# A change to a kernel

A Trainium2 kernel in raw Bass. Each change is traced through the code before it is run; then its result is given, and at the end why.

## The inputs

From the reference program:

~~~python
kernel_name = 'mk_conv_attn_hybrid_d2_conv_nhwc256_r4_432037'
~~~

The reference program's inputs, by name, type and shape:

~~~text
x: float32 [4, 16, 16, 64]
L0_conv_offset_w: float32 [3, 3, 64, 27]
L0_conv_offset_b: float32 [1, 1, 1, 27]
L0_conv_dcn_weight: float32 [64, 64, 3, 3]
L1_attn_w_qkv: float32 [768, 64]
L1_attn_w_out: float32 [64, 256]
L1_attn_b_out: float32 [64]
L1_attn_w1: float32 [256, 64]
L1_attn_wv: float32 [256, 64]
L1_attn_w2: float32 [64, 256]
L1_attn_ln1_g: float32 [64]
L1_attn_ln1_b: float32 [64]
L1_attn_ln2_g: float32 [64]
L1_attn_ln2_b: float32 [64]
L1_ffn_U_i: float32 [64, 64]
L1_ffn_V_i: float32 [64, 64]
L1_ffn_b_i: float32 [64]
L1_ffn_U_f: float32 [64, 64]
L1_ffn_V_f: float32 [64, 64]
L1_ffn_b_f: float32 [64]
L1_ffn_U_c: float32 [64, 64]
L1_ffn_V_c: float32 [64, 64]
L1_ffn_b_c: float32 [64]
L1_ffn_U_o: float32 [64, 64]
L1_ffn_V_o: float32 [64, 64]
L1_ffn_b_o: float32 [64]
~~~

## The kernel

This version passes the check below. Parts that the changes do not touch are left out, as marked.

~~~python
from contextlib import ExitStack
import numpy as np
import concourse.bass as bass
from concourse import mybir
F32 = mybir.dt.float32
BF16 = mybir.dt.bfloat16
ALU = mybir.AluOpType
ACT = mybir.ActivationFunctionType
AX = mybir.AxisListType
P = 128
B, SIDE, C = 4, 16, 64
N = SIDE * SIDE
TAPS = 9
OFFS = 3 * TAPS
OFFS2 = 2 * OFFS
ZC = TAPS * C // 2
HALVES = N // P
NHEADS, HD = 8, 32
HG = NHEADS * HD // P
HPG = NHEADS // HG
DFF = 256
FT = DFF // P
TT = 32
NT = N // TT
STEPS = TT
HC = C // 2
RING = 2 * STEPS
HATS_AT = 3
BATCH = 3
TOKENS_AT = (4, 7, 10)
CHANNELS_AT = (5, 8, 11)
KEYS_AT = (4, 7, 10)
VALUES_AT = (6, 9)
SLOTS = 2 * BATCH
TURNS = 3
UNIT_RING = 4
FIRST = -9
EXP_SHIFT = 20.0
HEADS = (11, 19)
FIRST_TILE_FROM = 18
PROJECT = 18
SUMMED = 21
WIDEN = 20
GELU = 20
PROJECTED = 19
GATED = 22
PRODUCT = 23
NARROW = 24
NARROWED = 26
STATS = (21, 26, 28)
AGGR = (22, 26, 29)
CENTRED = (24, 27)
SCALED = (25, 28, 30)
CELL_INPUT = 30
CELL_READY = 31
LEAD = 32
OUT_LAG = 2
GN_EPS = LN_EPS = 1e-5
COLS_LOAD = 4608
COLS_GROUPS = 4096
NS_STEP = 780
NS_FILL = 54
MOST = 3 * 512
COLS_EARLY = 512
NS_SCORES, NS_TURN, NS_WEIGH, NS_QUERIES = 570, 300, 320, 580
NS_PROJECT, NS_WIDEN, NS_NARROW, NS_INPUT, NS_PRELOAD, NS_STATES = 430, 545, 420, 140, 600, 210
K_ID, K_PAIR = 0, P
K_BASE = K_PAIR + P
K_GRID = K_BASE + HALVES * TAPS * 2
K_MASK = K_GRID + SIDE
K_END = K_MASK
CW_OW, CW_OB = 0, TAPS * OFFS2
CW_END = CW_OB + 1
AW_QKV, AW_OUT, AW_W1, AW_WV = 0, 768, 768 + HG * C, 768 + HG * C + DFF
AW_W2 = AW_WV + DFF
AW_BO = AW_W2 + FT * C
AW_END = AW_BO + 1
LW_V, LW_U, LW_END = 0, 3 * C, 6 * C
VEC_BO, VEC_G1, VEC_B1, VEC_G2, VEC_B2 = range(5)
def hybrid_kernel(nc, x_fm2, x_fm, conv_w, dcn_w, attn_w, lstm_w, vecs, consts, out):
    ctx = ExitStack()
    with ctx:
        def sb(name, shape, dt=F32):
            return ctx.enter_context(nc.sbuf_tensor(name, shape, dt))
        def bank(name):
            return ctx.enter_context(nc.psum_tensor(name, [P, 512], F32))
        def sem(name):
            return ctx.enter_context(nc.semaphore(name))
        X2 = sb("X2", [P, 2, N])
        X = sb("X", [C, B, N])
        CW = sb("CW", [P, CW_END])
        DW = sb("DW", [P, 2, TAPS * C])
        AW = sb("AW", [P, AW_END])
        LW = sb("LW", [C + 1, LW_END])
        VEC = sb("VEC", [P, 5, C])
        K = sb("K", [P, K_END])
# ... lines 97 to 100 left out
        OW = CW[:, CW_OW:CW_OB].rearrange("p (t o) -> p t o", t=TAPS)
        OB = CW[0:OFFS2, CW_OB:CW_OB + 1]
# ... lines 103 to 108 left out
        XN = sb("XN", [P, 2, SIDE + 2, SIDE + 2])
        XC = sb("XC", [P, 2, N])
        OM = sb("OM", [OFFS2, 2, N])
        POS = sb("POS", [P, 2, B, TAPS, HALVES])
        MK = sb("MK", [P, B, TAPS, HALVES])
        HAT = sb("HAT", [P, 2, B, TAPS, HALVES, SIDE])
        A = sb("A", [P, SLOTS, HALVES, N])
        AT = sb("AT", [P, SLOTS, 2, HALVES, P])
        Z = sb("Z", [P, 2, B, TAPS, C])
        T0F = sb("T0F", [C, B, N])
        T0 = sb("T0", [P, NT, C])
        st0 = sb("st0", [P, B, HALVES, 6])
        mv0 = sb("mv0", [P, B, HALVES, 2])
        rs0 = sb("rs0", [P, B, HALVES])
        T0T = sb("T0T", [P, B, HALVES, C])
        YT = sb("YT", [P, B, HALVES, 2, C])
        Y = sb("Y", [P, NT, C])
        YB = sb("YB", [P, NT, C])
        TB = sb("TB", [P, NT, C])
        YF = sb("YF", [P, B, N])
        KF = sb("KF", [P, HG, B, N])
        V = sb("V", [P, B, HALVES, NHEADS * HD])
        QS = sb("QS", [P, HG, B, TT])
        nmax = sb("nmax", [P, UNIT_RING])
        rinv = sb("rinv", [P, UNIT_RING])
        E = sb("E", [P, UNIT_RING, N])
        ET = sb("ET", [P, 2, HALVES, P])
        O = sb("O", [P, HG, TT, B])
        AY = sb("AY", [P, P])
        R1 = sb("R1", [P, C])
        R2 = sb("R2", [P, C])
        X1 = sb("X1", [P, C])
        GE = sb("GE", [P, FT, P])
        FF = sb("FF", [P, FT, P])
        st = sb("st", [P, 3, 6])
        mv = sb("mv", [P, 3, 2])
        rs = sb("rs", [P, 3, 1])
        half_neg = sb("half_neg", [P, NT])
        T1 = sb("T1", [P, NT, C])
        LN3 = sb("LN3", [P, C])
        XT = sb("XT", [C + 1, NT, TT, B])
        VW = sb("VW", [P, 3, C])
        UW = sb("UW", [C + 1, 3, C])
        H = sb("H", [P, RING, B])
        SU = sb("SU", [C, B, 3])
        TO = sb("TO", [C, B])
        OUT = sb("OUT", [P, 2, C])
        FB = sb("FB", [P, 512], BF16)
# ... lines 157 to 160 left out
        b_cv = banks[4:6]
        b_x, b_y, b_k = banks[3], banks[6], banks[7]
        b_c0, b_c1, b_cs, b_s0, b_s1, b_et, b_pv, b_t = banks
        b_cell = [b_c0, b_c1]
        b_s = [b_s0, b_s1]
        b_s_first = [b_s1, b_c1, b_et]
        b_et_first, b_pv_first, b_pv_last = b_cs, b_c0, b_et
        CS = b_cs[C:P, 0:3 * B].rearrange("p (b q) -> p b q", q=3)
        TC = b_cs[C:P, 3 * B:4 * B]
        GT = b_cs[0:C, 0:3 * B].rearrange("p (b q) -> p b q", q=3)
        ld_x, ld_x1, ld_cw, ld_dw, ld_aw, ld_lw, ld_k, ld_v, zeroed, fb_zero, cs_zero = (sem(n) for n in (
            "ld_x", "ld_x1", "ld_cw", "ld_dw", "ld_aw", "ld_lw", "ld_k", "ld_v", "zeroed", "fb_zero", "cs_zero"))
        v_link = sem("v_link")
        p_link = sem("p_link")
        gn_sent, gn_avg, gn_var, gn_rs, xn_done, xc_done = (sem(n) for n in (
            "gn_sent", "gn_avg", "gn_var", "gn_rs", "xn_done", "xc_done"))
        om_mm, om_low, om_sb, omt_done, mask_act, dist, hat_abs, hat_act = (sem(n) for n in (
            "om_mm", "om_low", "om_sb", "omt_done", "mask_act", "dist", "hat_abs", "hat_act"))
        z_mm, z_sb, a_done, at_mm, at_sb, cv_mm, t0f_done = (sem(n) for n in (
            "z_mm", "z_sb", "a_done", "at_mm", "at_sb", "cv_mm", "t0f_done"))
        t0_mm, t0_sb, ln0_st, ln0_mv, ln0_rs, y_done, yt_mm, yf_done = (sem(n) for n in (
            "t0_mm", "t0_sb", "ln0_st", "ln0_mv", "ln0_rs", "y_done", "yt_mm", "yf_done"))
        t0_moved, y_moved, e_first = sem("t0_moved"), sem("y_moved"), sem("e_first")
        k_mm, k_sb, v_mm, v_sb, yb_done = (sem(n) for n in ("k_mm", "k_sb", "v_mm", "v_sb", "yb_done"))
        q_mm, q_done, s_mm, s_max, e_done, e_inv, e_norm, et_mm, et_sb, pv_mm, o_done = (sem(n) for n in (
            "q_mm", "q_done", "s_mm", "s_max", "e_done", "e_inv", "e_norm", "et_mm", "et_sb", "pv_mm", "o_done"))
        yf_mm, o_early = sem("yf_mm"), sem("o_early")
        y_mm, r_done, ay_done, h_mm, ge_done, ff_done, ff_mm, t_mv, t_rs, t1_done, ln3_done, xt_mm, xt_done = (
            sem(n) for n in ("y_mm", "r_done", "ay_done", "h_mm", "ge_done", "ff_done", "ff_mm", "t_mv",
                             "t_rs", "t1_done", "ln3_done", "xt_mm", "xt_done"))
        centred, x1_done = sem("centred"), sem("x1_done")
        s_neg, gated = sem("s_neg"), sem("gated")
        st_done = sem("st_done")
        tp_link = sem("tp_link")
        lw_done, ig_mm, o_mm, gates, o_gate, u_done, cell, tanh_c, h_done = (sem(n) for n in (
            "lw_done", "ig_mm", "o_mm", "gates", "o_gate", "u_done", "cell", "tanh_c", "h_done"))
        out_mm, out_add, stored = (sem(n) for n in ("out_mm", "out_add", "stored"))
        block = ctx.enter_context(nc.Block())
        GROUPS = [(b, k) for b in range(B) for k in range(TAPS)]
        UNITS = [(hg, b) for hg in range(HG) for b in range(B)]
        NU = len(UNITS)
        LAST = NT * STEPS
        def start(m):
            return m * STEPS - LEAD
        def at(g):
            return [(m, g - start(m)) for m in range(NT) if (FIRST if m else FIRST_TILE_FROM) <= g - start(m) < LEAD]
        def leaving(g):
            m, o = divmod(g - OUT_LAG, STEPS)
            return m - 1 if o == 0 and 1 <= m <= NT else None
        SCORES_AT = [-3] + [2 * u - 1 for u in range(1, NU)]
        EXP_AT = [2 * u for u in range(NU)]
        SUM_AT = [2 * u + 1 for u in range(NU)]
        TURN_AT = [2 * u + 2 for u in range(NU)]
        TURNED_AT = [2 * u + 3 for u in range(NU)]
        WEIGH_AT = [2 * u + 4 for u in range(NU)]
        def queries_at(m):
            return -6 if m == 1 else -9
        EVERY = range(start(0) + FIRST_TILE_FROM, LAST + OUT_LAG + 2)
        def unit(m, u):
            return UNITS[u] if m else (u % HG, u // HG)
        def score_bank(m, u):
            return b_s[u % 2] if m else b_s_first[u % 3]
        def sum_of(m, u):
            return score_bank(m, u)[:, N:N + 1]
        def normalised_on_pool(n):
            return n if n <= NU - 2 else max(NU, n) - 2
        def queries_ready(m):
            return B + m
        def gate_out(m, gate, rows, cols):
            half, place = ((0, 0), (0, P), (C, 0))[gate]
            return b_cell[m % 2][half + rows.start:half + rows.stop, place + cols.start:place + cols.stop]
        @block.sync
        def _(sp):
# ... lines 234 to 238 left out
            for b in range(B):
                sp.wait_ge(t0_sb, b + 1)
                for q in range(P // TT):
                    sp.dma_start(T0[b:P:B, q::P // TT, :], T0T[TT * q:TT * (q + 1), b, :, :]).then_inc(t0_moved, 16)
                sp.wait_ge(y_done, b + 1)
                for q in range(P // TT):
                    sp.dma_start(Y[b:P:B, q::P // TT, :], YT[TT * q:TT * (q + 1), b, :, 0, :]).then_inc(y_moved, 16)
            for m in range(NT):
                sp.wait_ge(out_add, m + 1)
# ... lines 248 to 252 left out
        def _(pool):
            def link(ins, n=[0]):
                n[0] += 1
                ins.then_inc(p_link, 1)
                pool.wait_ge(p_link, n[0])
            nc.gpsimd.memset(XN[:], 0.0).then_inc(zeroed, 1)
# ... lines 259 to 264 left out
            pool.wait_ge(gn_var, 1)
            link(nc.gpsimd.tensor_scalar(gvar[:], gvar[:], GN_EPS, None, ALU.add))
            nc.gpsimd.tensor_tensor(grs[:, :, 0], gvar[:, :, 0], half_neg[:, 0:2], ALU.pow).then_inc(gn_rs, 1)
            pool.wait_ge(ld_lw, 16)
            for g, s in ((0, 0.5), (1, 1.0), (2, 0.5)):
                nc.gpsimd.tensor_scalar(VW[0:C, g, :], LW[0:C, LW_V + C * g:LW_V + C * (g + 1)], 0.5 * s, None,
                                        ALU.mult).then_inc(lw_done, 1)
                nc.gpsimd.tensor_scalar(UW[:, g, :], LW[:, LW_U + C * g:LW_U + C * (g + 1)], s, None,
                                        ALU.mult).then_inc(lw_done, 1)
            def first_root(b):
                pool.wait_ge(ln0_mv, b + 1)
                link(nc.gpsimd.tensor_scalar(rs0[:, b, :], mv0[:, b, :, 1], LN_EPS, None, ALU.add))
                nc.gpsimd.tensor_tensor(rs0[:, b, :], rs0[:, b, :], half_neg[:, 0:HALVES], ALU.pow).then_inc(ln0_rs, 1)
            def residuals():
                pool.wait_ge(ld_v, 16)
                pool.wait_ge(y_moved, 16 * B * P // TT)
                nc.gpsimd.tensor_tensor(YB[:], Y[:], VEC[:, VEC_BO:VEC_BO + 1, :].to_broadcast([P, NT, C]),
                                        ALU.add).then_inc(yb_done, 1)
                pool.wait_ge(t0_moved, 16 * B * P // TT)
                nc.gpsimd.tensor_tensor(TB[:], T0[:], VEC[:, VEC_B2:VEC_B2 + 1, :].to_broadcast([P, NT, C]),
                                        ALU.add).then_inc(yb_done, 1)
            def inverse_root(m, j):
                i = 3 * m + j + 1
                pool.wait_ge(t_mv, i)
                nc.gpsimd.tensor_scalar(rs[:, j, :], mv[:, j, 1:2], LN_EPS, None, ALU.add).then_inc(tp_link, 1)
                pool.wait_ge(tp_link, i)
                nc.gpsimd.tensor_tensor(rs[:, j, :], rs[:, j, :], half_neg[:, 0:1], ALU.pow).then_inc(t_rs, 1)
            def normalised(m, u):
                i = NU * m + u
                pool.wait_ge(e_inv, i + 1)
                r = i % UNIT_RING
                nc.gpsimd.tensor_scalar(E[:, r, :], E[:, r, :], rinv[:, r:r + 1], 1.0, ALU.mult, ALU.mult
                                        ).then_inc(e_norm, 1)
# ... lines 298 to 309 left out
        def _(pe):
            def fill(cols, idle):
                while cols >= 128:
                    n = min(cols, 512)
                    nc.tensor.matmul(idle[:, 0:n], FB[:, 0:P], FB[:, 0:n], start=True, stop=True)
                    cols -= n
# ... lines 316 to 319 left out
            nc.tensor.matmul(b_misc[:, 0:4], pair, gme[:].rearrange("p j s -> p (j s)"),
                             start=True, stop=True).then_inc(gn_avg, 1)
            fill(COLS_GROUPS, banks[7])
            pe.wait_ge(ld_cw, 16)
# ... lines 324 to 330 left out
            def z(i):
                b, pt = divmod(i, 2)
                if i >= 3:
                    pe.wait_ge(z_sb, 2 * (i - 2))
                for m in range(2):
                    nc.tensor.matmul(b_z[2 * (i % 3) + m][:, 0:ZC],
                                     XC[:, b // 2, P * pt:P * (pt + 1)], DW[:, b % 2, ZC * m:ZC * (m + 1)],
                                     start=True, stop=True).then_inc(z_mm, 1)
            pe.wait_ge(ld_dw, 16)
            pe.wait_ge(xc_done, 2)
# ... lines 341 to 364 left out
            def gather(g):
                b, k = GROUPS[g]
                pe.wait_ge(at_sb, g + 1)
                if k == 0 and b >= 2:
                    pe.wait_ge(t0f_done, 2 * (b - 1))
                for pt in range(2):
                    mm = nc.tensor.matmul(b_cv[b % 2][C * pt:C * (pt + 1), 0:N], Z[:, pt, b, k, :],
                                          AT[:, g % SLOTS, pt, :, :], start=(k == 0), stop=(k == TAPS - 1))
                mm.then_inc(cv_mm, 1)
            def tokens(b):
                pe.wait_ge(t0f_done, 2 * (b + 1))
                if b == 0:
                    pe.wait_ge(z_sb, 4 * B)
                else:
                    pe.wait_ge(yf_done, b)
                for h in range(HALVES):
                    mm = nc.tensor.transpose(b_x[:, C * h:C * (h + 1)], T0F[:, b, P * h:P * (h + 1)], ident[0:C, 0:C])
                mm.then_inc(t0_mm, 1)
            def channels(b):
                pe.wait_ge(y_done, b + 1)
                for h in range(HALVES):
                    mm = nc.tensor.transpose(b_x[:, P * h:P * (h + 1)], YT[:, b, h, :, :].rearrange("p d c -> p (d c)"),
                                             ident)
                mm.then_inc(yt_mm, 1)
            def keys_queries(b):
# ... lines 390 to 395 left out
                for hg in range(HG):
                    r = slice(C * hg, C * (hg + 1))
                    nc.tensor.matmul((b_y, b_k)[hg][:, 0:N], AW[r, AW_QKV + 256 + P * hg:AW_QKV + 256 + P * (hg + 1)],
                                     YF[r, b, :], start=True, stop=True).then_inc(k_mm, 1)
                for hg in range(HG):
                    if b == B - 1:
# ... lines 402 to 408 left out
            def values(b):
                pe.wait_ge(k_sb, 2 * (b + 1))
                pe.wait_ge(q_done, b + 1)
                for h in range(HALVES):
                    r = slice(C * h, C * (h + 1))
                    mm = nc.tensor.matmul((b_y, b_k)[h][:, 0:256], YF[r, b, P * h:P * (h + 1)],
                                          AW[r, AW_QKV + 512:AW_QKV + 768], start=True, stop=True)
                mm.then_inc(v_mm, 1)
            def queries(m):
                pe.wait_ge(et_sb, NU * m)
                pe.wait_ge(r_done, 2 * m - 1)
                for hg in range(HG):
                    mm = nc.tensor.matmul(b_et[:, P * hg:P * (hg + 1)], AW[0:C, AW_QKV + P * hg:AW_QKV + P * (hg + 1)],
                                          YF[0:C, :, TT * m:TT * (m + 1)], start=True, stop=True)
                mm.then_inc(q_mm, 1)
            def scores(m, u):
                hg, b = unit(m, u)
                i = NU * m + u
                if m == 0:
                    pe.wait_ge(k_sb, 2 * (b + 1))
                    pe.wait_ge(q_done, b + 1)
                elif u == 0:
                    pe.wait_ge(q_done, queries_ready(m))
                if i == 0:
                    pe.wait_ge(t0f_done, 2 * (B - 1))
# ... lines 434 to 445 left out
            def turn_probs(m, u):
                i = NU * m + u
                if m >= 1 and u == 0:
                    pe.wait_ge(q_done, queries_ready(m))
                elif i >= 1:
                    pe.wait_ge(et_sb, i)
# ... lines 452 to 538 left out
            def project(m, hg):
                pe.wait_ge(o_done, HG * m + hg + 1)
                mm = nc.tensor.matmul(b_et[:, 0:C], O[:, hg, :, :].rearrange("p t b -> p (t b)"),
                                      AW[:, AW_OUT + C * hg:AW_OUT + C * (hg + 1)], start=(hg == 0), stop=(hg == HG - 1),
                                      skip_group_check=True)
                if hg == HG - 1:
                    mm.then_inc(y_mm, 1)
            def widen(m, part):
                dst = (b_t, b_pv)[part]
                pe.wait_ge(ay_done, m + 1)
                for j in range(FT):
                    w = AW_W1 + P * (FT * part + j)
                    mm = nc.tensor.matmul(dst[:, P * j:P * (j + 1)], AW[:, w:w + P], AY[:], start=True, stop=True)
                mm.then_inc(h_mm, 1)
            def narrow(m):
                pe.wait_ge(ff_done, m + 1)
                for j in range(FT):
                    mm = nc.tensor.matmul(b_t[:, 0:C], FF[:, j, :], AW[:, AW_W2 + C * j:AW_W2 + C * (j + 1)],
                                          start=(j == 0), stop=(j == FT - 1))
                mm.then_inc(ff_mm, 1)
            def turn_input(m):
                pe.wait_ge(ln3_done, m + 1)
                nc.tensor.transpose(b_t[0:C, 0:P], LN3[:], ident).then_inc(xt_mm, 1)
            def turn_states(m):
                pe.wait_ge(h_done, STEPS * (m + 1))
                pe.wait_ge(xt_done, min(m + 2, NT))
                r = slice(STEPS * (m % 2), STEPS * (m % 2) + STEPS)
                nc.tensor.transpose(b_t[:, 0:C], H[0:C, r, :].rearrange("p s b -> p (s b)"), ident[0:C, 0:C]
                                    ).then_inc(out_mm, 1)
            def preload(m):
                pe.wait_ge(xt_done, m + 1)
                if m >= 2:
                    pe.wait_ge(gates, STEPS * (m - 1))
                    pe.wait_ge(o_gate, STEPS * (m - 1))
                else:
                    pe.wait_ge(lw_done, 6)
                    pe.wait_ge(zeroed, 7)
                for gate in range(3):
                    nc.tensor.matmul(gate_out(m, gate, slice(0, C), slice(0, P)), UW[:, gate, :],
                                     XT[:, m, :, :].rearrange("p s b -> p (s b)"), start=(gate != 1), stop=True,
                                     skip_group_check=True)
            def planned(g):
                ns = 0
                for m, o in at(g):
                    ns += NS_QUERIES * (o == queries_at(m)) + NS_SCORES * (o in SCORES_AT) + NS_WEIGH * (o in WEIGH_AT)
                    ns += NS_TURN * (o in TURN_AT) + NS_PROJECT * (o in (PROJECT, PROJECT + 1)) + NS_PROJECT // 2 * (o == PROJECT + 2)
                    ns += NS_WIDEN * (o in (WIDEN, WIDEN + 1)) + NS_NARROW * (o == NARROW)
                    ns += NS_INPUT * (o == CELL_INPUT) + NS_PRELOAD * (o == CELL_READY)
                return ns + NS_STATES * (leaving(g) is not None)
# ... lines 588 to 616 left out
            def gate_sums(m, s, gate):
                for r in (slice(0, HC), slice(HC, C)):
                    mm = nc.tensor.matmul(gate_out(m, gate, r, slice(B * s, B * (s + 1))), VW[0:C, gate, r],
                                          H[0:C, (STEPS * m + s - 1) % RING, :], start=False, stop=True,
                                          skip_group_check=True)
                return mm
            for g in EVERY:
                if 0 <= g < LAST:
# ... lines 625 to 629 left out
                    idle = b_cell[(m + 1) % 2]
                    cols = min(P * ((NS_STEP - planned(g)) // NS_FILL), MOST)
                    if g == LAST - 1:
                        cols = 0
# ... lines 634 to 639 left out
        def _(act):
            act.dma_start(K[:], consts).then_inc(ld_k, 16)
            act.dma_start(X[:], x_fm).then_inc(ld_x1, 16)
            act.dma_start(LW[:], lstm_w).then_inc(ld_lw, 16)
            nc.scalar.preload_act_table(ACT.Sigmoid)
            act.wait_ge(gn_rs, 1)
            act.wait_ge(xn_done, 2)
# ... lines 647 to 649 left out
            def z_out(i):
                b, pt = divmod(i, 2)
                for m in range(2):
                    act.wait_ge(z_mm, 2 * i + m + 1)
                    nc.scalar.copy(Z[:, pt, b, :, :].rearrange("p k f -> p (k f)")[:, ZC * m:ZC * (m + 1)],
                                   b_z[2 * (i % 3) + m][:, 0:ZC]).then_inc(z_sb, 1)
            act.wait_ge(om_mm, 1)
            for j in range(2):
                nc.scalar.activation(OM[:, j, :], b_om[0:OFFS2, N * j:N * (j + 1)], ACT.Identity, bias=OB
                                     ).then_inc(om_low, 1)
            z_out(0)
            act.wait_ge(omt_done, 1)
            for i in range(4):
                j, h = divmod(i, 2)
                src = b_omt[:, OFFS2 * i:OFFS2 * (i + 1)].rearrange("p (b o) -> p b o", b=2)[:, :, 18:27]
                nc.scalar.activation(MK[:, 2 * j:2 * j + 2, :, h], src, ACT.Tanh, scale=0.5).then_inc(mask_act, 1)
            def hats_abs(b):
                v = HAT[:, :, b, :, :, :].rearrange("p d k h v -> p d (k h v)")
                act.wait_ge(dist, b + 1)
                nc.scalar.activation(v, v, ACT.Abs).then_inc(hat_abs, 1)
            def hats_relu(b):
                v = HAT[:, :, b, :, :, :].rearrange("p d k h v -> p d (k h v)")
                act.wait_ge(hat_abs, b + 1)
                nc.scalar.activation(v, v, ACT.Relu, bias=1.0, scale=-1.0).then_inc(hat_act, 1)
            z_out(1)
            z_out(2)
# ... lines 676 to 679 left out
            def tokens_out(b):
                act.wait_ge(t0_mm, b + 1)
                act.wait_ge(ln0_st, b + 1)
                nc.scalar.copy(T0T[:, b, :, :].rearrange("p h c -> p (h c)"), b_x[:, 0:P]).then_inc(t0_sb, 1)
            def channels_out(b):
                act.wait_ge(yt_mm, b + 1)
                nc.scalar.copy(YF[:, b, :], b_x[:, 0:N]).then_inc(yf_done, 1)
            def keys_out(b):
                for hg in range(HG if b < B - 1 else 1):
                    act.wait_ge(k_mm, 2 * b + hg + 1)
                    if hg == 0 and b < B - 1:
                        act.wait_ge(q_done, b + 1)
                    nc.scalar.copy(KF[:, hg, b, :], (b_y, b_k)[hg][:, 0:N]).then_inc(k_sb, 1)
            def values_out(b):
                act.wait_ge(v_mm, b + 1)
                for h in range(HALVES if b < B - 2 else 1):
                    nc.scalar.copy(V[:, b, h, :], (b_y, b_k)[h][:, 0:256]).then_inc(v_sb, 1)
            def exponents(m, u):
                i = NU * m + u
                act.wait_ge(s_max, i + 1)
                if i >= UNIT_RING:
                    act.wait_ge(et_mm, i - UNIT_RING + 1)
                r = i % UNIT_RING
                nc.scalar.activation(E[:, r, :], score_bank(m, u)[:, 0:N], ACT.Sigmoid, bias=nmax[:, r:r + 1],
                                     accum_out=sum_of(m, u)).then_inc(e_done, 1)
            def turned(m, u):
                i = NU * m + u
                act.wait_ge(et_mm, i + 1)
                if i >= 2:
                    act.wait_ge(pv_mm, i - 1)
                nc.scalar.copy(ET[:, i % 2, :, :].rearrange("p h q -> p (h q)"), (b_et if m else b_et_first)[:, 0:N]
                               ).then_inc(et_sb, 1)
            for g, (b, k) in enumerate(GROUPS):
                if k == HATS_AT and b + 1 < B:
                    hats_abs(b + 1)
                if k == HATS_AT + 2 and b + 1 < B:
                    hats_relu(b + 1)
                act.wait_ge(at_mm, g + 1)
                if g >= SLOTS:
                    act.wait_ge(cv_mm, g - SLOTS + 1)
                nc.scalar.copy(AT[:, g % SLOTS, :, :, :].rearrange("p a h q -> p (a h q)"), b_at[g % TURNS][:]
                               ).then_inc(at_sb, 1)
                j = g // BATCH
                if g % BATCH == BATCH - 1:
                    if j in TOKENS_AT:
                        tokens_out(TOKENS_AT.index(j))
                    if j in CHANNELS_AT:
                        channels_out(CHANNELS_AT.index(j))
                    if j in VALUES_AT:
                        values_out(VALUES_AT.index(j))
                    if j - 1 in KEYS_AT[:-1]:
                        keys_out(KEYS_AT.index(j - 1))
            keys_out(2)
            tokens_out(3)
            exponents(0, 0)
            exponents(0, 1)
            values_out(2)
            channels_out(3)
            keys_out(3)
            exponents(0, 2)
            turned(0, 0)
            turned(0, 1)
            exponents(0, 3)
            values_out(3)
            turned(0, 2)
            for u in range(4, NU):
                exponents(0, u)
                turned(0, u - 1)
            turned(0, NU - 1)
            def queries_out(m):
                act.wait_ge(q_mm, B + m)
                act.wait_ge(s_mm, NU * m)
                nc.scalar.mul(QS[:].rearrange("p g b t -> p (g b t)"), b_et[:, 0:2 * P], HD ** -0.5).then_inc(q_done, 1)
            def gelu(m):
                act.wait_ge(h_mm, 2 * m + 1)
                ge = GE[:].rearrange("p j q -> p (j q)")
                nc.scalar.activation(ge, b_t[:, 0:FT * P], ACT.Erf, scale=2 ** -0.5).then_inc(ge_done, 1)
            act.wait_ge(zeroed, 7)
            for g in EVERY:
                if 0 <= g < LAST:
                    m, s = divmod(g, STEPS)
                    act.wait_ge(ig_mm, g + 1)
                    nc.scalar.activation(GT[:, :, 1:3].rearrange("p b g -> p g b"),
                                         b_cell[m % 2][0:C, 0:2 * P].rearrange("p (g s b) -> p g s b", g=2, b=B)[:, :, s, :],
                                         ACT.Tanh).then_inc(gates, 1)
                    act.wait_ge(o_mm, g + 1)
                    nc.scalar.activation(TO[:], gate_out(m, 2, slice(0, C), slice(B * s, B * (s + 1))), ACT.Tanh
                                         ).then_inc(o_gate, 1)
                    act.wait_ge(cell, g + 1)
                    nc.scalar.activation(TC, CS[:, :, 2], ACT.Tanh, scale=0.5).then_inc(tanh_c, 1)
                for m, o in at(g):
                    if m > 0 and o == queries_at(m) + 1:
                        queries_out(m)
                    if m > 0 and o in EXP_AT:
                        exponents(m, EXP_AT.index(o))
                    if m > 0 and o in TURNED_AT:
                        turned(m, TURNED_AT.index(o))
                    if o == PROJECTED:
                        act.wait_ge(yf_mm, m + 1)
                        nc.scalar.activation(AY[0:C, :], b_t[0:C, 0:P], ACT.Identity, bias=AW[0:C, AW_BO:AW_BO + 1]
                                             ).then_inc(ay_done, 1)
                    if o == GELU:
                        gelu(m)
        @block.vector
        def _(dve):
            def link(ins, n=[0]):
                n[0] += 1
                ins.then_inc(v_link, 1)
                dve.wait_ge(v_link, n[0])
            nc.vector.memset(FB[:], 0.0).then_inc(fb_zero, 1)
            dve.wait_ge(ld_x, 16)
            for j in range(2):
                ins = nc.vector.bn_stats(gstat[:, j, :], X2[:, j, :])
            link(ins)
            for j in range(2):
                ins = nc.vector.bn_aggr(gmv[:, j, :], gstat[:, j, :])
            link(ins)
            nc.vector.tensor_copy(gme[:, :, 0:1], gmv[:, :, 0:1]).then_inc(gn_sent, 1)
            link(nc.vector.tensor_tensor(gsq[:], gmv[:, :, 0:1], gmv[:, :, 0:1], ALU.mult))
            nc.vector.tensor_tensor(gme[:, :, 1:2], gsq[:], gmv[:, :, 1:2], ALU.add).then_inc(gn_sent, 1)
            dve.wait_ge(gn_avg, 1)
            link(nc.vector.tensor_copy(gmv[:].rearrange("p j s -> p (j s)"), b_misc[:, 0:4]))
            link(nc.vector.tensor_tensor(gsq[:], gmv[:, :, 0:1], gmv[:, :, 0:1], ALU.mult))
            nc.vector.tensor_tensor(gvar[:], gmv[:, :, 1:2], gsq[:], ALU.subtract).then_inc(gn_var, 1)
            dve.wait_ge(zeroed, 7)
            dve.wait_ge(gn_rs, 1)
            for j in range(2):
                nc.vector.tensor_scalar(XN[:, j, 1:SIDE + 1, 1:SIDE + 1],
                                        X2[:, j, :].rearrange("p (y x) -> p y x", y=SIDE),
                                        gmv[:, j, 0:1], grs[:, j, :], ALU.subtract, ALU.mult).then_inc(xn_done, 1)
            for j in range(2):
                dve.wait_ge(om_low, j + 1)
# ... lines 812 to 816 left out
            for i in range(4):
# ... lines 818 to 820 left out
                for bb in range(2):
                    ins = nc.vector.tensor_tensor(POS[:, :, 2 * j + bb, :, h].rearrange("p d k -> p k d"),
                                                  src[:, bb], base[:, h], ALU.add)
            link(ins)
            pos = POS[:].rearrange("p d b k h -> p (d b k h)")
            nc.vector.tensor_scalar(MK[:], MK[:], 0.5, 0.5, ALU.mult, ALU.add)
            link(nc.vector.tensor_scalar(pos, pos, 0.0, float(SIDE + 1), ALU.max, ALU.min))
            def distances(b):
                kh = TAPS * HALVES
                p_b = POS[:, :, b, :, :].rearrange("p d k h -> p d (k h)")
                nc.vector.tensor_tensor(HAT[:, :, b, :, :, :].rearrange("p d k h v -> p d (k h) v"),
                                        p_b[:, :, :, None].to_broadcast([P, 2, kh, SIDE]),
                                        grid[:, None, None, :].to_broadcast([P, 2, kh, SIDE]),
                                        ALU.subtract).then_inc(dist, 1)
            def masked(b):
                dve.wait_ge(hat_act, b + 1)
                v = HAT[:, 0, b, :, :, :].rearrange("p k h v -> p (k h) v")
                m = MK[:, b, :, :].rearrange("p k h -> p (k h)")
                link(nc.vector.tensor_tensor(v, v, m[:, :, None].to_broadcast([P, TAPS * HALVES, SIDE]), ALU.mult))
            def sampled(b):
                dve.wait_ge(cv_mm, TAPS * (b + 1))
                if b == 0:
                    dve.wait_ge(ld_x1, 16)
                low, high = (b_cv[b % 2][C * i:C * (i + 1), 0:N] for i in range(2))
                nc.vector.tensor_tensor(T0F[:, b, :], low, X[:, b, :], ALU.add).then_inc(t0f_done, 1)
                dve.wait_ge(t0f_done, 2 * b + 1)
                nc.vector.tensor_tensor(T0F[:, b, :], high, T0F[:, b, :], ALU.add).then_inc(t0f_done, 1)
            def token_stats(b):
                dve.wait_ge(t0_mm, b + 1)
                for h in range(HALVES):
                    ins = nc.vector.bn_stats(st0[:, b, h, :], b_x[:, C * h:C * (h + 1)])
                ins.then_inc(ln0_st, 1)
                dve.wait_ge(ln0_st, b + 1)
                for h in range(HALVES):
                    ins = nc.vector.bn_aggr(mv0[:, b, h, :], st0[:, b, h, :])
                ins.then_inc(ln0_mv, 1)
            def token_norm(b):
                dve.wait_ge(ln0_rs, b + 1)
                dve.wait_ge(t0_sb, b + 1)
                for h in range(HALVES):
                    ins = nc.vector.tensor_scalar(YT[:, b, h, :, :], T0T[:, b, h, None, :].to_broadcast([P, 2, C]),
                                                  mv0[:, b, h, 0:1], rs0[:, b, h:h + 1], ALU.subtract, ALU.mult)
                ins.then_inc(y_done, 1)
            def first_queries(b):
                dve.wait_ge(q_mm, b + 1)
                if b == B - 1:
                    ins = nc.vector.tensor_scalar(QS[:, :, b, :], b_x[:, 0:HG * TT].rearrange("p (g t) -> p g t", g=HG),
                                                  HD ** -0.5, None, ALU.mult)
                else:
                    for hg in range(HG):
                        ins = nc.vector.tensor_scalar(QS[:, hg, b, :], (b_y, b_k)[hg][:, N:N + TT], HD ** -0.5, None,
                                                      ALU.mult)
                ins.then_inc(q_done, 1)
            def last_keys():
                dve.wait_ge(k_mm, 2 * B)
                nc.vector.tensor_copy(KF[:, 1, B - 1, :], b_k[:, 0:N]).then_inc(k_sb, 1)
            def second_values(b):
                dve.wait_ge(v_mm, b + 1)
                nc.vector.tensor_copy(V[:, b, 1, :], b_k[:, 0:256]).then_inc(v_sb, 1)
            def largest(m, u):
                i = NU * m + u
                dve.wait_ge(s_mm, i + 1)
                r = i % UNIT_RING
                nc.vector.tensor_reduce(nmax[:, r:r + 1], score_bank(m, u)[:, 0:N], AX.X, ALU.max, negate=True
                                        ).then_inc(s_neg, 1)
            def shifted(m, u):
                i = NU * m + u
                dve.wait_ge(s_neg, i + 1)
                r = i % UNIT_RING
                nc.vector.tensor_scalar(nmax[:, r:r + 1], nmax[:, r:r + 1], EXP_SHIFT, None, ALU.subtract
                                        ).then_inc(s_max, 1)
            def inverse_sum(m, u):
                i = NU * m + u
                dve.wait_ge(e_done, i + 1)
                if i >= UNIT_RING:
                    dve.wait_ge(e_norm, normalised_on_pool(i - UNIT_RING + 1))
                r = i % UNIT_RING
                nc.vector.reciprocal(rinv[:, r:r + 1], sum_of(m, u)).then_inc(e_inv, 1)
            def normalised(u):
                dve.wait_ge(e_inv, u + 1)
                r = u % UNIT_RING
                nc.vector.tensor_scalar(E[:, r, :], E[:, r, :], rinv[:, r:r + 1], None, ALU.mult).then_inc(e_first, 1)
            distances(0)
            distances(1)
            for g, (b, k) in enumerate(GROUPS):
                if k == 0:
                    masked(b)
                if k == 3 and b + 2 < B:
                    distances(b + 2)
# ... lines 910 to 912 left out
                nc.vector.tensor_tensor(A[:, g % SLOTS, :, :].rearrange("p h (y x) -> p h y x", y=SIDE),
                                        HAT[:, 0, b, k, :, :, None].to_broadcast(sh),
                                        HAT[:, 1, b, k, :, None, :].to_broadcast(sh), ALU.mult).then_inc(a_done, 1)
                j, last = divmod(g, BATCH)
                if last == BATCH - 1 and j in TOKENS_AT:
                    sampled(TOKENS_AT.index(j))
                if last == 1 and j in CHANNELS_AT:
                    token_stats(CHANNELS_AT.index(j))
                if last == 0 and j - 2 in TOKENS_AT:
                    token_norm(TOKENS_AT.index(j - 2))
                if last == 0 and j - 3 in TOKENS_AT:
                    first_queries(TOKENS_AT.index(j - 3))
            def heads_early(hg):
                dve.wait_ge(pv_mm, NU - HG)
                nc.vector.tensor_copy(O[:, hg, :, 0:B - 1].rearrange("p t b -> p b t"),
                                      b_pv_first[:, P * hg:P * hg + TT * (B - 1)].rearrange("p (b t) -> p b t", b=B - 1)
                                      ).then_inc(o_early, 1)
            def heads_last(hg):
                dve.wait_ge(pv_mm, NU)
                nc.vector.tensor_copy(O[:, hg, :, B - 1], b_pv_last[:, P * hg + TT * (B - 1):P * (hg + 1)]).then_inc(o_done, 1)
            token_norm(2)
            sampled(3)
            first_queries(2)
            token_stats(3)
            largest(0, 0)
            shifted(0, 0)
            largest(0, 1)
            shifted(0, 1)
            token_norm(3)
            second_values(2)
            inverse_sum(0, 0)
            inverse_sum(0, 1)
            largest(0, 2)
            shifted(0, 2)
            last_keys()
            first_queries(3)
            inverse_sum(0, 2)
            largest(0, 3)
            shifted(0, 3)
            second_values(3)
            inverse_sum(0, 3)
            for u in range(4, NU):
                largest(0, u)
                shifted(0, u)
                if u >= 5:
                    inverse_sum(0, u - 1)
            normalised(6)
            inverse_sum(0, 7)
            normalised(7)
            for hg in range(HG):
                heads_early(hg)
            for hg in range(HG):
                heads_last(hg)
            def heads_out(m, hg):
                dve.wait_ge(pv_mm, NU * m + B * (hg + 1))
                dve.wait_ge(y_mm, m)
                nc.vector.tensor_copy(O[:, hg, :, :].rearrange("p t b -> p b t"),
                                      b_pv[:, P * hg:P * (hg + 1)].rearrange("p (b t) -> p b t", b=B)).then_inc(o_done, 1)
            def norm_stats(m, j, src):
                nc.vector.bn_stats(st[:, j, :], src).then_inc(st_done, 1)
            def norm_aggr(m, j):
                dve.wait_ge(st_done, 3 * m + j + 1)
                nc.vector.bn_aggr(mv[:, j, :], st[:, j, :]).then_inc(t_mv, 1)
            def norm_apply(m, j, dst, src):
                dve.wait_ge(t_rs, 3 * m + j + 1)
                return nc.vector.tensor_scalar(dst, src, mv[:, j, 0:1], rs[:, j, :], ALU.subtract, ALU.mult)
            def centre(m, j, r, gain):
                dve.wait_ge(t_mv, 3 * m + j + 1)
                nc.vector.scalar_tensor_tensor(out=r, in0=r, scalar=mv[:, j, 0:1], in1=VEC[:, gain, :],
                                               op0=ALU.subtract, op1=ALU.mult).then_inc(centred, 1)
            def scale(m, j, dst, r, bias):
                dve.wait_ge(centred, 2 * m + j + 1)
                dve.wait_ge(t_rs, 3 * m + j + 1)
                return nc.vector.scalar_tensor_tensor(out=dst, in0=r, scalar=rs[:, j, :], in1=bias,
                                                      op0=ALU.mult, op1=ALU.add)
            def beside_gates(g):
                for m, o in at(g):
                    if m == 0 and o == FIRST_TILE_FROM:
                        dve.wait_ge(et_sb, NU)
                        nc.vector.memset(CS, 0.0).then_inc(cs_zero, 1)
                        nc.vector.memset(GT[:, :, 0], 0.0).then_inc(cs_zero, 1)
                    if m > 0 and o in EXP_AT:
                        largest(m, EXP_AT.index(o))
                    if m > 0 and o in HEADS:
                        heads_out(m, HEADS.index(o))
                    if o == SUMMED:
                        dve.wait_ge(y_mm, m + 1)
                        if m == 0:
                            dve.wait_ge(yb_done, 1)
                        nc.vector.tensor_tensor(R1[:], b_et[:, 0:C], YB[:, m, :], ALU.add).then_inc(r_done, 1)
                    if m == 0 and o == AGGR[0]:
                        norm_aggr(m, 0)
                    if o == GATED:
                        ge = GE[:].rearrange("p j q -> p (j q)")
                        dve.wait_ge(ge_done, m + 1)
                        nc.vector.scalar_tensor_tensor(out=ge, in0=ge, scalar=1.0, in1=b_t[:, 0:FT * P],
                                                       op0=ALU.add, op1=ALU.mult).then_inc(gated, 1)
                    if o == CENTRED[0]:
                        centre(m, 0, R1[:], VEC_G1)
                    if o == SCALED[0]:
                        scale(m, 0, X1[:], R1[:], VEC[:, VEC_B1, :]).then_inc(x1_done, 1)
                    if o == PRODUCT:
                        dve.wait_ge(gated, m + 1)
                        dve.wait_ge(h_mm, 2 * m + 2)
                        nc.vector.tensor_tensor(FF[:].rearrange("p j q -> p (j q)"), b_pv[:, 0:FT * P],
                                                GE[:].rearrange("p j q -> p (j q)"), ALU.mult).then_inc(ff_done, 1)
                    if o == NARROWED:
                        dve.wait_ge(ff_mm, m + 1)
                        dve.wait_ge(x1_done, m + 1)
                        nc.vector.scalar_tensor_tensor(out=R2[:], in0=b_t[:, 0:C], scalar=0.5, in1=X1[:],
                                                       op0=ALU.mult, op1=ALU.add).then_inc(r_done, 1)
                    if o == STATS[1]:
                        dve.wait_ge(r_done, 2 * m + 2)
# ... lines 1026 to 1028 left out
                    if o == SCALED[1]:
                        if m == 0:
                            dve.wait_ge(yb_done, 2)
                        scale(m, 1, T1[:, m, :], R2[:], TB[:, m, :]).then_inc(t1_done, 1)
                    if o == AGGR[2]:
                        norm_aggr(m, 2)
                    if o == SCALED[2]:
                        norm_apply(m, 2, LN3[:], T1[:, m, :]).then_inc(ln3_done, 1)
                    if o == CELL_READY:
                        dve.wait_ge(xt_mm, m + 1)
                        nc.vector.tensor_copy(XT[0:C, m, :, :].rearrange("p t b -> p (t b)"), b_t[0:C, 0:P]
                                              ).then_inc(xt_done, 1)
                if leaving(g - 1) is not None:
                    m = leaving(g - 1)
                    dve.wait_ge(out_mm, m + 1)
                    if m >= 2:
                        dve.wait_ge(stored, 16 * (m - 1))
                    nc.vector.scalar_tensor_tensor(out=OUT[:, m % 2, :], in0=b_t[:, 0:C], scalar=0.5, in1=T1[:, m, :],
                                                   op0=ALU.mult, op1=ALU.add).then_inc(out_add, 1)
            def beside_tanh(g):
                for m, o in at(g):
                    if m > 0 and o in SUM_AT:
                        inverse_sum(m, SUM_AT.index(o))
                    if m > 0 and o in EXP_AT:
                        shifted(m, EXP_AT.index(o))
                    if o == STATS[0]:
                        dve.wait_ge(r_done, 2 * m + 1)
                        norm_stats(m, 0, R1[:])
                    if m > 0 and o == AGGR[0]:
                        norm_aggr(m, 0)
                    if o == STATS[2]:
                        dve.wait_ge(t1_done, m + 1)
                        norm_stats(m, 2, T1[:, m, :])
                    if o == AGGR[1]:
                        norm_aggr(m, 1)
            for g in EVERY:
                cell_step = 0 <= g < LAST
                if cell_step:
                    if g >= 1:
                        dve.wait_ge(h_done, g)
                    else:
                        dve.wait_ge(cs_zero, 2)
                    nc.vector.scalar_tensor_tensor(out=SU[:, :, 2], in0=H[0:C, (g - 1) % RING, :], scalar=0.5,
                                                   in1=CS[:, :, 2], op0=ALU.mult, op1=ALU.mult).then_inc(u_done, 1)
                beside_gates(g)
                if cell_step:
                    dve.wait_ge(gates, g + 1)
                    dve.wait_ge(u_done, g + 1)
                    nc.vector.tensor_tensor_scan(CS.rearrange("p b q -> p (b q)"),
                                                 GT.rearrange("p b q -> p (b q)"),
                                                 SU[:].rearrange("p b q -> p (b q)"), 0.0,
                                                 op0=ALU.mult, op1=ALU.add).then_inc(cell, 1)
                beside_tanh(g)
                if cell_step:
# ... lines 1083 to 1086 left out
                    nc.vector.scalar_tensor_tensor(out=H[0:C, g % RING, :], in0=TO[:], scalar=1.0, in1=TC,
                                                   op0=ALU.add, op1=ALU.mult).then_inc(h_done, 1)
def shape_constants():
    k = np.zeros((P, K_END), np.float32)
    p = np.arange(P)
    k[p, K_ID + p] = 1.0
    k[:, K_PAIR:K_PAIR + P] = np.where(p[:, None] // 2 == p[None, :] // 2, 0.5, 0.0)
    base = np.zeros((P, HALVES, TAPS, 2), np.float32)
    for h in range(HALVES):
# ... lines 1096 to 1136 left out
def kernel(**inputs):
    import concourse.bacc as _bacc
    from concourse.bass_utils import run_bass_kernel_spmd as _run
    nc = _bacc.Bacc("TRN2", target_bir_lowering=False, num_devices=1)
    arrays = packed(inputs)
    args = [nc.dram_tensor(f"in_{n}", a.shape, F32, kind="ExternalInput").ap() for n, a in arrays.items()]
    out = nc.dram_tensor("out_0_dram", (NT, P, C), F32, kind="ExternalOutput").ap()
    hybrid_kernel(nc, *args, out)
    r = _run(nc, [{f"in_{n}": a for n, a in arrays.items()}], core_ids=[0])
    tiles = r.results[0]["out_0_dram"].reshape(NT, TT, B, C)
    return tiles.transpose(2, 0, 1, 3).reshape(B, SIDE, SIDE, C)
~~~

## The check

Each version is built for the chip and then run in the instruction-level simulator with its race detector on. The run must end, and the outputs must be finite and agree with the reference within bounds. A version can fail by a data race, a semaphore race, a deadlock, NaN or inf, wrong values, a read of memory that it has not written, or a refusal by the build. The simulator fills memory that was never written with NaN and refuses most reads of bytes that still belong to an earlier tile.

## Change 1, to the kernel above

~~~diff
--- before.py
+++ after.py
@@ -36,6 +36,7 @@
 UNIT_RING = 4
 FIRST = -9
 EXP_SHIFT = 20.0
+FLT_MAX = 3.0e38
 HEADS = (11, 19)
 FIRST_TILE_FROM = 18
 PROJECT = 18
@@ -133,6 +134,7 @@
         rinv = sb("rinv", [P, UNIT_RING])
         E = sb("E", [P, UNIT_RING, N])
         ET = sb("ET", [P, 2, HALVES, P])
+        JUNK = sb("JUNK", [P, N])
         O = sb("O", [P, HG, TT, B])
         AY = sb("AY", [P, P])
         R1 = sb("R1", [P, C])
@@ -189,7 +191,7 @@
             sem(n) for n in ("y_mm", "r_done", "ay_done", "h_mm", "ge_done", "ff_done", "ff_mm", "t_mv",
                              "t_rs", "t1_done", "ln3_done", "xt_mm", "xt_done"))
         centred, x1_done = sem("centred"), sem("x1_done")
-        s_neg, gated = sem("s_neg"), sem("gated")
+        gated = sem("gated")
         st_done = sem("st_done")
         tp_link = sem("tp_link")
         lw_done, ig_mm, o_mm, gates, o_gate, u_done, cell, tanh_c, h_done = (sem(n) for n in (
@@ -700,7 +702,7 @@
                 if i >= UNIT_RING:
                     act.wait_ge(et_mm, i - UNIT_RING + 1)
                 r = i % UNIT_RING
-                nc.scalar.activation(E[:, r, :], score_bank(m, u)[:, 0:N], ACT.Sigmoid, bias=nmax[:, r:r + 1],
+                nc.scalar.activation(E[:, r, :], score_bank(m, u)[:, 0:N], ACT.Sigmoid, bias=nmax[:, r:r + 1], scale=-1.0,
                                      accum_out=sum_of(m, u)).then_inc(e_done, 1)
             def turned(m, u):
                 i = NU * m + u
@@ -749,7 +751,7 @@
             def queries_out(m):
                 act.wait_ge(q_mm, B + m)
                 act.wait_ge(s_mm, NU * m)
-                nc.scalar.mul(QS[:].rearrange("p g b t -> p (g b t)"), b_et[:, 0:2 * P], HD ** -0.5).then_inc(q_done, 1)
+                nc.scalar.mul(QS[:].rearrange("p g b t -> p (g b t)"), b_et[:, 0:2 * P], -(HD ** -0.5)).then_inc(q_done, 1)
             def gelu(m):
                 act.wait_ge(h_mm, 2 * m + 1)
                 ge = GE[:].rearrange("p j q -> p (j q)")
@@ -865,10 +867,10 @@
                 dve.wait_ge(q_mm, b + 1)
                 if b == B - 1:
                     ins = nc.vector.tensor_scalar(QS[:, :, b, :], b_x[:, 0:HG * TT].rearrange("p (g t) -> p g t", g=HG),
-                                                  HD ** -0.5, None, ALU.mult)
+                                                  -(HD ** -0.5), None, ALU.mult)
                 else:
                     for hg in range(HG):
-                        ins = nc.vector.tensor_scalar(QS[:, hg, b, :], (b_y, b_k)[hg][:, N:N + TT], HD ** -0.5, None,
+                        ins = nc.vector.tensor_scalar(QS[:, hg, b, :], (b_y, b_k)[hg][:, N:N + TT], -(HD ** -0.5), None,
                                                       ALU.mult)
                 ins.then_inc(q_done, 1)
             def last_keys():
@@ -881,14 +883,8 @@
                 i = NU * m + u
                 dve.wait_ge(s_mm, i + 1)
                 r = i % UNIT_RING
-                nc.vector.tensor_reduce(nmax[:, r:r + 1], score_bank(m, u)[:, 0:N], AX.X, ALU.max, negate=True
-                                        ).then_inc(s_neg, 1)
-            def shifted(m, u):
-                i = NU * m + u
-                dve.wait_ge(s_neg, i + 1)
-                r = i % UNIT_RING
-                nc.vector.tensor_scalar(nmax[:, r:r + 1], nmax[:, r:r + 1], EXP_SHIFT, None, ALU.subtract
-                                        ).then_inc(s_max, 1)
+                nc.vector.tensor_scalar(JUNK[:], score_bank(m, u)[:, 0:N], EXP_SHIFT, FLT_MAX, ALU.subtract, ALU.min,
+                                        accum_out=nmax[:, r:r + 1]).then_inc(s_max, 1)
             def inverse_sum(m, u):
                 i = NU * m + u
                 dve.wait_ge(e_done, i + 1)
@@ -935,25 +931,20 @@
             first_queries(2)
             token_stats(3)
             largest(0, 0)
-            shifted(0, 0)
             largest(0, 1)
-            shifted(0, 1)
             token_norm(3)
             second_values(2)
             inverse_sum(0, 0)
             inverse_sum(0, 1)
             largest(0, 2)
-            shifted(0, 2)
             last_keys()
             first_queries(3)
             inverse_sum(0, 2)
             largest(0, 3)
-            shifted(0, 3)
             second_values(3)
             inverse_sum(0, 3)
             for u in range(4, NU):
                 largest(0, u)
-                shifted(0, u)
                 if u >= 5:
                     inverse_sum(0, u - 1)
             normalised(6)
@@ -1049,8 +1040,6 @@
                 for m, o in at(g):
                     if m > 0 and o in SUM_AT:
                         inverse_sum(m, SUM_AT.index(o))
-                    if m > 0 and o in EXP_AT:
-                        shifted(m, EXP_AT.index(o))
                     if o == STATS[0]:
                         dve.wait_ge(r_done, 2 * m + 1)
                         norm_stats(m, 0, R1[:])
~~~

### Trace

1. The diff in order.
 - New constant `FLT_MAX = 3.0e38`.
 - New SBUF tensor `JUNK [P, N]` fp32, 1024 bytes a partition.
 - Semaphore `s_neg` is deleted.
 - `exponents` gains `scale=-1.0`.
 - `queries_out` multiplies by `-(HD ** -0.5)`.
 - `first_queries` does the same in both branches.
 - `largest` becomes a `tensor_scalar` from the score bank into `JUNK`, with `accum_out=nmax[:, r:r + 1]`, incrementing `s_max`. `shifted` is deleted.
 - The `shifted` calls go, from the m = 0 sequence and from `beside_tanh`.

2. Space: the growth is 1 KiB. The larger tensors are Z 18,432 bytes, A and AT 12,288 each, HAT 9,216, KF and V 8,192 each, AW 6,148, DW 4,608, and X, T0F and YF 4,096 each. These sum to about 92 KB, and the rest are small, so usable SBUF is not approached.

3. Sign algebra. Do all writers of `QS` flip? For m = 0, `first_queries(b)` runs for b = 0..2 through the `else` branch and b = 3 through `b_x`; both carry the minus. For m ≥ 1, `queries_out(m)` carries it. No other printed line writes `QS`. With t = -s in the score bank, the old bias was -max(s) - 20. The new one is min over columns of min(t - 20, 3e38), which is min(t) - 20 = -max(s) - 20, the same number. `exponents` then evaluates sigmoid(-1·t + bias) = sigmoid(s - max(s) - 20). For a row with s = 3, 1: t = -3, -1; t - 20 = -23, -21; the minimum is -23; the arguments are 3 - 23 = -20 and 1 - 23 = -22. The old path gave -3 - 20 = -23 as bias, so the values match.

4. What does the accumulator reduce with? The second ALU operation is `ALU.min` and its scalar is 3e38. If the scalar acts per element, it changes nothing; if it seeds the reduction, it is neutral for a minimum. Both readings give min(t) - 20. 3e38 lies below the largest fp32, so it is finite. A reduction by addition would be wrong, but the call names no addition. The Trainium skill does not say which operation the accumulator output uses; min is the only reduction for which this call's arguments fit together.

5. Operand legality. The input is one fp32 PSUM tensor, `score_bank(m, u)[:, 0:N]`, 128 × 256. The Trainium skill's PSUM page allows a VectorE instruction at most one tensor input from PSUM, and there is one. The outputs `JUNK` and `nmax` are fp32 in SBUF, all starting at partition 0. Both scalars are immediates. A two-SBUF-input quadrant hang cannot arise.

6. First reads of the new bytes: nothing reads `JUNK`. `nmax` column r is written by `largest` before `s_max`, and ACT waits `s_max >= i + 1`. For i = 0 that is 1, reached by the first `largest`; for i = 7 it is 8. One increment per unit before (from `shifted`) and one per unit now: the counts agree, 8 per tile. The increment sits on the instruction that writes the accumulator, in the same shape as ACT's `accum_out=sum_of` with `e_done`.

7. Does the removed `s_neg` leave a hanging wait? Its two printed uses, the increment in `largest` and the wait in `shifted`, both go. Part of `scores` is left out; no printed line there names it.

8. Can `nmax` be overwritten while ACT still reads it? Ring of 4. `largest(0, 4)` overwrites column 0, read by exponent 0; `inverse_sum(0, 3)` stands before it and waits `e_done >= 4`, so exponents 0 to 3 are finished. That one wait also covers `largest` 5, 6 and 7. For m = 1, u = 0, i = 8, column 0 was read by exponent 4; `inverse_sum(0, 7)` waited `e_done >= 8`. For m = 1, u = 4 at o = 8, `inverse_sum(1, u)` ran at o = 2u + 1, so unit 3 at o = 7, before it. Closed throughout.

9. Is the score bank still handed over in order? DVE reads columns 0:256, then ACT reads them and writes column 256 as the sum. ACT's wait on `s_max` follows the read itself, where previously it followed through `s_neg`. DVE's reciprocal of the sum waits `e_done`. No DVE read of that bank remains in flight when ACT starts. A `scores` wait on the bank's release lies in left-out lines, but those events are still posted at or after the read.

10. The removed wait also drained DVE between neighbours. Before: `largest(0,0)`, wait `s_neg >= 1`, `shifted`. Now `largest(0,0)` is followed by `wait_ge(s_mm, 2)` and `largest(0,1)`. Does anything depend on that drain? The two share only `JUNK`: a write after a write. Both come from one VectorE queue, which the Trainium skill gives as strict FIFO. Its ScalarE/VectorE hazard warning concerns a read after a write, and no instruction reads `JUNK`. The printed `bn_stats` pair, where only the last is linked and `bn_aggr` reads both results, rests on the same in-order completion. The accumulators go to different columns, 0 and 1, and the second's accumulation does not read the first's output. After `largest(0,1)` comes `token_norm(3)`, which waits on its own semaphores.

11. Later `largest` pairs: u = 4 and u = 5 are adjacent with `s_mm` between, the same case. Units 5 and 6 have `inverse_sum(0, 4)` between. For m ≥ 1 consecutive calls are two steps apart, with `h_done` waits between them.

12. Deadlock: `s_max` now comes in `beside_gates` rather than `beside_tanh`, earlier in DVE order, and depends only on `s_mm`. No wait was added, so no new cycle can be formed.

13. Weighing. The arithmetic is equivalent, counts match and rings are guarded. The riskiest new access is the repeated write of `JUNK` by back-to-back `largest` calls, closed by VectorE's in-order queue and by the absence of any reader. What remains is the accumulator's reduce operation, where min with 3e38 is consistent either way. The forecast is that the version passes.

Verdict before the run: it passes the check (chance of passing: 80 in 100).

### Result

The version failed with a data race.

~~~text
RaceCondition: Single-core race (core 0)
WRITE(JUNK) without proper synchronization with prior op WRITE(JUNK) which is DVE instruction #106, but this WRITE is only synchronized with DVE instructions through #103.
Prior Instruction I-6947 : DVE TensorScalarPtr wait:S[s_mm]>=1 out=[dt.float32@JUNK_set:[[256, 128], [1, 256]], dt.float32@nmax_set:[[4, 128], [1, 1]]] in=[dt.float32@bank4_set:[[512, 128], [1, 256]], 20, 300000000000000000000000000000000000000] op0=AluOpType.subtract reverse0=False op1=AluOpType.min reverse1=False apply_transpose=False is_tensor_scalar_addr=False is_scalar_tensor_tensor=False is_tensor_tensor_scan=False negate_second_output=False  update:S[s_max]++1
Current Instruction I-6949 : DVE TensorScalarPtr wait:S[s_mm]>=2 out=[dt.float32@JUNK_set:[[256, 128], [1, 256]], dt.float32@nmax_set+1:[[4, 128], [1, 1]]] in=[dt.float32@bank1_set:[[512, 128], [1, 256]], 20, 300000000000000000000000000000000000000] op0=AluOpType.subtract reverse0=False op1=AluOpType.min reverse1=False apply_transpose=False is_tensor_scalar_addr=False is_scalar_tensor_tensor=False is_tensor_tensor_scan=False negate_second_output=False  update:S[s_max]++1
~~~

## Trying a fix

The message sets `largest(0, 1)` (I-6949, `s_mm` >= 2) against `largest(0, 0)` (I-6947, `s_mm` >= 1). Both write all of `JUNK`. The later write is covered only through DVE instruction #103, while the prior write is #106. The change gave every unit one shared `JUNK` and deleted `shifted`, whose `s_neg` wait had confirmed each `largest` complete. Queue order does not confirm it, and `s_mm` only reports PE. Units 4 and 5 are adjacent too. Between 5 and 6, and between 6 and 7, `inverse_sum(0, u - 1)` waits for `e_done` >= u, which leaves out the newest `largest`. With one shared `JUNK`, a repair must prove the previous scratch write finished. Waiting in `largest` for `s_max` >= i does so for every pair with no extra memory, so one line covers all calls.

~~~diff
--- before.py
+++ after.py
@@ -884,4 +884,5 @@
                 dve.wait_ge(s_mm, i + 1)
                 r = i % UNIT_RING
+                dve.wait_ge(s_max, i)
                 nc.vector.tensor_scalar(JUNK[:], score_bank(m, u)[:, 0:N], EXP_SHIFT, FLT_MAX, ALU.subtract, ALU.min,
                                         accum_out=nmax[:, r:r + 1]).then_inc(s_max, 1)
~~~

Exactly i calls precede unit i and each adds one to `s_max`, so the wait proves the previous `JUNK` write complete. Unit 0 waits for 0 and passes. Later increments come after the wait in the same queue, and the wait needs only earlier DVE work, so neither a semaphore race nor a deadlock follows. No space is added. The remaining risk is a fault the race hid, chiefly whether the accumulator really reduces with `ALU.min`. Chance of passing: 80 in 100.

The patched version passed the check.

The run confirms the added `s_max` wait and the negated-score minimum together, in the simulator; the patched version was not run on a chip. The patch cures the fault: each `largest` starts only after the previous `JUNK` write is complete. It gives up overlap between adjacent calls, such as units 0 and 1, which separate scratch slots could keep. For m >= 1 the earlier write is already covered: for `largest(1, 0)` by the `e_done` >= 8 wait in `inverse_sum(0, 7)`, and for the later calls by the `h_done` waits.

## Why change 1 failed

The rule that decides the case comes from the message: a second VectorE write to the same bytes needs a wait or an explicit drain that covers the first write's completion, even where both stand in one queue.

In the passing kernel `largest` wrote only its own `nmax` column, so neighbouring units shared no output bytes, and the `s_neg` wait in `shifted` stood between them as well.

On a chip this pair should do no harm (not run): no line reads `JUNK`, so either write order leaves the results alone, and the two accumulators go to different columns.

The trace in hindsight. Step 10 found the exact pair and closed it wrongly with "Both come from one VectorE queue, which the Trainium skill gives as strict FIFO". FIFO is issue order. The Trainium skill's VectorE page says an instruction that is not held starts before the pipe is empty, and a missing reader does not answer a race check on writes. The `bn_stats` pair cited there is no precedent: its writes go to different `gstat[:, j, :]` slices. Nearer printed evidence was `sampled`, which waits on `t0f_done` between two writes to `T0F[:, b, :]` (the second also reads it).

Step 11 repeats the error for units 4 and 5, and counts `inverse_sum(0, 4)` as enough between units 5 and 6, although its wait reaches `largest` only through unit 4.

Step 13 rests its forecast on the same two grounds as step 10. Step 2 calls the rest small but leaves out `E`, `YT` and `XT`, 4,096 bytes a partition each; its conclusion about space still stands.

Steps 3 and 8 hold, and the patched version passes with the min accumulator that step 4 expected.

To carry over. When a change sends an unwanted result to one scratch tensor, check each consecutive pair of writes on that engine for a wait that covers the earlier write's completion, even if nothing reads the scratch. When a wait such as the one on `s_neg` is removed, check which same-engine overlap it would have ordered.
